# A change to a kernel

A Trainium2 kernel in raw Bass. Each change is traced through the code before it is run; then its result is given, and at the end why.

## The inputs

From the reference program:

~~~python
kernel_name = 'mk_vit_tower_d1_tok_img2048_r4_e84625'
_drawn_inputs = setup_inputs
def setup_inputs(seed: int=0):
    np.random.seed(seed)
    _w = jnp.asarray
    def _rec_inputs():
        import jax
        import jax.numpy as jnp
        _rk = jax.random.key(seed)
        x = -0.00178296 + 0.498989 * jax.random.normal(jax.random.fold_in(_rk, 1), (32, 256, 64, 2), jnp.float32)
        return x
    x = _rec_inputs()
    def _L0_tok_setup():
        import jax, jax.numpy as jnp
        import numpy as np
        H, N, CCH, LLEN = (256, 64, 1, 512)
        key = jax.random.key(seed)
        k1, k2 = jax.random.split(key, 2)
        log_dt = jax.random.uniform(k1, (H,), jnp.float32, float(np.log(0.001)), float(np.log(0.1)))
        C = 0.5 * jax.random.normal(k2, (CCH, H, N, 2), jnp.float32)
        log_w_real = jnp.full((H, N), float(np.log(0.5)), jnp.float32)
        w_imag = jnp.broadcast_to(np.pi * jnp.arange(N, dtype=jnp.float32), (H, N)) + jnp.zeros((H, N), jnp.float32)
        return {'C': C, 'log_dt': log_dt, 'log_w_real': log_w_real, 'w_imag': w_imag, 'L': LLEN}
    _L0_tok_all = _L0_tok_setup()
    _L0_tok_in = {k: v for k, v in _L0_tok_all.items() if k in ('log_dt', 'log_w_real', 'w_imag')}
    del _L0_tok_all
    def _L0_attn_setup():
        import jax, jax.numpy as jnp
        import numpy as np
        key = jax.random.key(seed)
        B, C, N = (8, 64, 512)
        x = jax.random.normal(key, (B, C, N), dtype=jnp.float32)
        return {'x': x}
    _L0_attn_all = _L0_attn_setup()
    _L0_attn_in = {k: v for k, v in _L0_attn_all.items() if k in ()}
    del _L0_attn_all
    def _L0_ffn_setup():
        import jax, jax.numpy as jnp
        import numpy as np
        B, S, D, E, FF, TOPK = (4, 512, 512, 8, 128, 2)
        key = jax.random.key(seed)
        k0, k1, k2, k3, k4 = jax.random.split(key, 5)
        x = jax.random.normal(k0, (B, S, D), dtype=jnp.float32)
        router_w = jax.random.normal(k1, (E, D), dtype=jnp.float32) * 0.02
        w1 = jax.random.normal(k2, (E, D, FF), dtype=jnp.float32) * 0.02
        w2 = jax.random.normal(k3, (E, FF, D), dtype=jnp.float32) * 0.02
        w3 = jax.random.normal(k4, (E, D, FF), dtype=jnp.float32) * 0.02
        return {'x': x, 'router_w': router_w, 'w1': w1, 'w2': w2, 'w3': w3}
    _L0_ffn_all = _L0_ffn_setup()
    _L0_ffn_in = {k: v for k, v in _L0_ffn_all.items() if k in ('router_w', 'w1', 'w2', 'w3')}
    del _L0_ffn_all
    return {'x': x, 'L0_tok_log_dt': _L0_tok_in['log_dt'], 'L0_tok_log_w_real': _L0_tok_in['log_w_real'], 'L0_tok_w_imag': _L0_tok_in['w_imag'], 'L0_ffn_router_w': _L0_ffn_in['router_w'], 'L0_ffn_w1': _L0_ffn_in['w1'], 'L0_ffn_w2': _L0_ffn_in['w2'], 'L0_ffn_w3': _L0_ffn_in['w3']}
def setup_inputs(seed=0):
    import zlib
    import numpy as np
    out = dict(_drawn_inputs(seed))
    spreads = {'L0_tok_log_w_real': (-0.6931471824645996, 0.2)}
    factors = {'L0_ffn_router_w': 3.686, 'L0_ffn_w1': 3.312, 'L0_ffn_w2': 3.242, 'L0_ffn_w3': 3.251}
    for name, (base, spread) in spreads.items():
        noise = np.random.default_rng([zlib.crc32(name.encode()), seed]).standard_normal(out[name].shape)
        drawn = base * np.exp(spread * noise) if base else spread * noise
        out[name] = jnp.asarray(drawn.astype(out[name].dtype))
    for name, factor in factors.items():
        out[name] = (out[name] * factor).astype(out[name].dtype)
    return out
~~~

## The kernel

This version passes the check below. Parts that the changes do not touch are left out, as marked.

~~~python
import math
import concourse.bass as bass
from concourse import mybir
from contextlib import ExitStack
F32 = mybir.dt.float32
BF16 = mybir.dt.bfloat16
F16 = mybir.dt.float16
I32 = mybir.dt.int32
U32 = mybir.dt.uint32
ALU = mybir.AluOpType
ACT = mybir.ActivationFunctionType
AX_X = mybir.AxisListType.X
P = 128
FINE = 128
FINE_LO = 16
EPS = 1e-5
DMA = 16
TURN = 6.2831850
HALF_TURN = 3.1415925
ROUND = 12582912.0
LOG2E = 1.0 / math.log(2.0)
TWO_PI = 2.0 * math.pi
LN2_PARTS = (0.693359375, math.log(2.0) - 0.693359375)
TWO_PI_PARTS = (6.28125, 1.9340515136718750e-3, TWO_PI - 6.28125 - 1.9340515136718750e-3)
TAYLOR = [1.0 / math.factorial(k) for k in range(7, 0, -1)]
HALVINGS = 6
EXPM1_LOW = -32.0
GROUP = 8
class Chain:
    def __init__(self, engine, semaphore, start=0):
        self.engine, self.semaphore, self.start, self.count = engine, semaphore, start, 0
    def step(self, instruction, held=None):
        self.count += 1
        instruction.then_inc(self.semaphore, 1)
        self.engine.wait_ge(self.semaphore, self.start + self.count)
        if held is not None:
            self.engine.sem_inc(held, 1)
def transpose(nc, out, in_, ident, start=True, stop=True):
    return nc.tensor.matmul(out, in_, ident, is_transpose=True, start=start, stop=stop, skip_group_check=True)
def build_tables(nc, D, T, sem):
    H = D["log_dt"].shape[0]
    N = D["w_imag"].shape[0]
    M = T["coarse_a"].shape[1] + 1
    POWERS = [a0 for a0 in range(FINE_LO)] + [FINE_LO * a1 for a1 in range(FINE // FINE_LO)] \
        + [FINE * m for m in range(1, M)]
    HI0 = FINE_LO
    CO0 = HI0 + FINE // FINE_LO
    ALL = len(POWERS)
    inputs_here = sem("inputs_here")
    consts_set = sem("consts_set")
    pool_chain = sem("pool_chain")
    v_chain = sem("v_chain")
    re_ready = sem("re_ready")
    angle_ready = sem("angle_ready")
    decay_ready = sem("decay_ready")
    lo_turns = sem("lo_turns")
    hi_turns = sem("hi_turns")
    sines_ready = sem("sines_ready")
    waves_ready = sem("waves_ready")
    abs_ready = sem("abs_ready")
    hi_scaled = sem("hi_scaled")
    with nc.Block() as block:
        @block.sync
        def _(sp):
            sp.dma_start(T["logs"][:, 0:H],
                         D["log_dt"].rearrange("(a h) -> a h", a=1).to_broadcast([P, H])).then_inc(inputs_here, DMA)
            for half in range(2):
                rows = slice(half * N, (half + 1) * N)
                sp.dma_start(T["w_imag"][rows, :], D["w_imag"][:, :]).then_inc(inputs_here, DMA)
                sp.dma_start(T["decay"][rows, :], D["log_w_real"][:, :]).then_inc(inputs_here, DMA)
            sp.dma_start(T["router_t"][:], D["router_t"].rearrange("(k p) e -> p k e", p=P)).then_inc(inputs_here, DMA)
        @block.gpsimd
        def _(pool):
            G = nc.gpsimd
            chain = Chain(pool, pool_chain)
            chain.step(G.memset(T["ident"][:], 0.0))
            chain.step(G.affine_select(out=T["ident"][:], in_=T["ident"][:], compare_op=ALU.not_equal, fill=1.0,
                                       base=0, pattern=[[-1, P]], channel_multiplier=1))
            chain.step(G.iota(T["ids_int"][:], pattern=[[1, T["expert_ids"].shape[1]]], base=0, channel_multiplier=0))
            G.tensor_copy(T["ident_b"][:], T["ident"][:]).then_inc(consts_set, 1)
            G.tensor_copy(T["ident16"][:], T["ident"][:]).then_inc(consts_set, 1)
            pool.wait_ge(inputs_here, 6 * DMA)
            rest = T["router_t"][:]
            for part in range(3):
                now = T["router_parts"][:, :, part, :]
                chain.step(G.tensor_copy(now, rest))
                if part < 2:
                    chain.step(G.tensor_tensor(rest, rest, now, ALU.subtract))
            G.tensor_copy(T["expert_ids"][:], T["ids_int"][:]).then_inc(consts_set, 1)
            G.memset(T["minus_half"][:], -0.5).then_inc(consts_set, 1)
            G.memset(T["quarter"][:], 0.5 * HALF_TURN).then_inc(consts_set, 1)
            pool.wait_ge(waves_ready, 1)
            hi = slice(HI0, CO0)
            G.tensor_tensor(T["cosine"][:, hi, :], T["cosine"][:, hi, :], T["size"][:, hi, :], ALU.mult)
            G.tensor_tensor(T["frac"][:, hi, :], T["frac"][:, hi, :], T["size"][:, hi, :], ALU.mult).then_inc(hi_scaled, 1)
            co = slice(CO0, ALL)
            G.tensor_tensor(T["coarse_a"][:], T["cosine"][:, co, :], T["size"][:, co, :], ALU.mult)
            G.tensor_tensor(T["coarse_b"][:], T["frac"][:, co, :], T["size"][:, co, :], ALU.mult).then_inc(consts_set, 1)
            pool.wait_ge(consts_set, 6)
            G.tensor_scalar(T["coarse_b"][0:N, :, :], T["coarse_b"][0:N, :, :], -1.0, None, ALU.mult)
            pool.wait_ge(waves_ready, 2)
            G.tensor_tensor(T["lo_cos"][:], T["cosine"][:, 0:FINE_LO, :], T["size"][:, 0:FINE_LO, :], ALU.mult)\
                .then_inc(consts_set, 1)
        @block.vector
        def _(dve):
            V = nc.vector
            step = Chain(dve, v_chain).step
            def horner(q, r):
                step(V.tensor_scalar(q, r, TAYLOR[0], None, ALU.mult))
                for c in TAYLOR[1:]:
                    step(V.scalar_tensor_tensor(out=q, in0=q, scalar=c, in1=r, op0=ALU.add, op1=ALU.mult))
            dve.wait_ge(inputs_here, 6 * DMA)
            x, k, r, dt, ki = (T[n][:] for n in ("logs", "k", "r", "dt", "ki"))
            step(V.tensor_scalar(k, x, LOG2E, ROUND, ALU.mult, ALU.add))
            step(V.tensor_scalar(k, k, ROUND, -126.0, ALU.subtract, ALU.max))
            step(V.tensor_scalar(k, k, 127.0, None, ALU.min))
            step(V.scalar_tensor_tensor(out=r, in0=k, scalar=-LN2_PARTS[0], in1=x, op0=ALU.mult, op1=ALU.add))
            step(V.scalar_tensor_tensor(out=r, in0=k, scalar=-LN2_PARTS[1], in1=r, op0=ALU.mult, op1=ALU.add))
# ... lines 119 to 121 left out
            step(V.scalar_tensor_tensor(out=dt, in0=dt, scalar=1.0, in1=ki.bitcast(F32), op0=ALU.add, op1=ALU.mult))
            re, im, wi, decay, rad, turns = (T[n][:] for n in ("re", "im", "w_imag", "decay", "rad", "turns"))
            step(V.tensor_tensor(im, wi, dt, ALU.mult))
            step(V.tensor_scalar(k, im, 1.0 / TWO_PI, ROUND, ALU.mult, ALU.add))
# ... lines 126 to 141 left out
                    last = V.scalar_tensor_tensor(out=T["frac"][:, i, :], in0=turns, scalar=float(POWERS[i]),
                                                  in1=T["whole"][:, i, :], op0=ALU.mult, op1=ALU.subtract)
# ... lines 144 to 161 left out
            step(V.tensor_tensor(t, er, decay, ALU.mult))
            step(V.tensor_tensor(gr, gr, t, ALU.subtract))
            step(V.tensor_tensor(gi, ei, decay, ALU.mult))
            step(V.tensor_tensor(t, er, wi, ALU.mult))
            step(V.tensor_tensor(gi, gi, t, ALU.add))
            lo, hi = slice(0, N), slice(N, P)
            vr, vi = T["vr"], T["vi"]
            step(V.scalar_tensor_tensor(out=vr[lo, :], in0=gr[lo, :], scalar=2.0, in1=d[lo, :], op0=ALU.mult, op1=ALU.mult))
            step(V.scalar_tensor_tensor(out=vi[lo, :], in0=gi[lo, :], scalar=-2.0, in1=d[lo, :], op0=ALU.mult, op1=ALU.mult))
            step(V.scalar_tensor_tensor(out=vr[hi, :], in0=gi[hi, :], scalar=2.0, in1=d[hi, :], op0=ALU.mult, op1=ALU.mult))
            step(V.scalar_tensor_tensor(out=vi[hi, :], in0=gr[hi, :], scalar=2.0, in1=d[hi, :], op0=ALU.mult, op1=ALU.mult))
            dve.wait_ge(waves_ready, 2)
            step(V.tensor_tensor(T["lo_sin"][:], T["frac"][:, 0:HI0, :], T["size"][:, 0:HI0, :], ALU.mult))
            dve.wait_ge(hi_scaled, 1)
            a, b, u = T["hi_a"][:], T["hi_b"][:], T["size"][:, HI0:CO0, :]
            co, si = T["cosine"][:, HI0:CO0, :], T["frac"][:, HI0:CO0, :]
            vrb = vr[:].unsqueeze(1).to_broadcast([P, CO0 - HI0, H])
            vib = vi[:].unsqueeze(1).to_broadcast([P, CO0 - HI0, H])
            step(V.tensor_tensor(a, co, vrb, ALU.mult))
            step(V.tensor_tensor(u, si, vib, ALU.mult))
            step(V.tensor_tensor(a, a, u, ALU.subtract))
            step(V.tensor_tensor(b, co, vib, ALU.mult))
            step(V.tensor_tensor(u, si, vrb, ALU.mult))
            step(V.scalar_tensor_tensor(out=b, in0=b, scalar=-1.0, in1=u, op0=ALU.mult, op1=ALU.subtract))
        @block.scalar
        def _(act):
            S = nc.scalar
            act.wait_ge(inputs_here, 6 * DMA)
            S.activation(T["decay"][:], T["decay"][:], ACT.Exp).then_inc(decay_ready, 1)
            act.wait_ge(re_ready, 1)
            for i in range(ALL):
                S.activation(T["size"][:, i, :], T["re"][:], ACT.Exp, scale=float(POWERS[i]))
            act.wait_ge(angle_ready, 1)
            S.activation(T["s"][:], T["rad"][:], ACT.Sin)
            S.activation(T["sh"][:], T["rad"][:], ACT.Sin, scale=0.5).then_inc(sines_ready, 1)
            act.wait_ge(consts_set, 5)
            for n, (turns, part) in enumerate(((hi_turns, slice(HI0, ALL)), (lo_turns, slice(0, HI0)))):
                act.wait_ge(turns, 1)
                S.activation(T["cosine"][:, part, :], T["frac"][:, part, :], ACT.Abs).then_inc(abs_ready, 1)
                act.wait_ge(abs_ready, n + 1)
                S.activation(T["frac"][:, part, :], T["frac"][:, part, :], ACT.Sin, scale=TURN)
                S.activation(T["cosine"][:, part, :], T["cosine"][:, part, :], ACT.Sin, scale=-TURN,
                             bias=T["quarter"][:, 0:1]).then_inc(waves_ready, 1)
def mix_tokens(nc, D, T, W, PS, sem):
    H = D["log_dt"].shape[0]
    N = D["w_imag"].shape[0]
    M = T["coarse_a"].shape[1] + 1
    B = D["c"].shape[3]
    GROUPS = H // GROUP
    HALF = GROUP // 2
    A1 = FINE // FINE_LO
    c_here = [sem(f"c_here{p}") for p in range(2)]
    c_copied = sem("c_copied")
    q_part_ready = sem("q_part_ready")
    p_part_ready = sem("p_part_ready")
    q_first = sem("q_first")
    p_first = sem("p_first")
    q_ready = sem("q_ready")
# ... lines 220 to 222 left out
    def c_count(g, p):
        return (g - p) * 2 * DMA + 4 * DMA
    def fine(table, q):
        return T[table][:, :, bass.ds(q * HALF, HALF)].rearrange("p a h -> p h a")
    def low(table, q):
        return fine(table, q).unsqueeze(2).to_broadcast([P, HALF, A1, FINE_LO])
    def high(table, q):
        return fine(table, q).unsqueeze(3).to_broadcast([P, HALF, A1, FINE_LO])
    def coarse(table, g):
        return T[table][:, :, bass.ds(g * GROUP, GROUP)].unsqueeze(3).to_broadcast([P, M - 1, GROUP, B])
    def over_steps(c):
        return c.unsqueeze(1).to_broadcast([P, M - 1, GROUP, B])
    with nc.Block() as block:
        @block.sync
        def _(sp):
            def load(g, p):
                for half in range(2):
                    rows = slice(half * N, (half + 1) * N)
                    for exchanged in range(2):
                        sp.dma_start(W["c"][p][rows, exchanged, :, :], D["c"][half ^ exchanged, :, bass.ds(g * GROUP, GROUP), :]).then_inc(c_here[p], DMA)
            load(0, 0)
            load(1, 1)
            with sp.Fori(1, GROUPS // 2) as i:
                for p in range(2):
                    for readers in (p_first, p_part_ready, c_copied):
                        sp.wait_ge(readers, 2 * i + p - 1)
                    load(2 * i + p, p)
        @block.gpsimd
        def _(pool):
            G = nc.gpsimd
            def p_part(g, p, first):
                pool.wait_ge(c_here[p], c_count(g, p))
                if not first:
                    pool.wait_ge(p_ready, g)
                G.tensor_tensor(W["p_part"][:], coarse("coarse_b", g), over_steps(W["c"][p][:, 1, :, :]), ALU.mult)\
                    .then_inc(p_part_ready, 1)
            def q_parts(g, first):
                for s in range(2):
                    q = 2 * g + s
                    if not first:
                        pool.wait_ge(q_ready, q - 1)
                    G.tensor_tensor(W["q_part"][s][:], high("hi_b", q), low("lo_sin", q), ALU.mult)\
                        .then_inc(q_part_ready, 1)
            p_part(0, 0, True)
            q_parts(0, True)
            with pool.Fori(0, GROUPS // 2 - 1) as i:
                for p in range(2):
                    p_part(2 * i + p + 1, 1 - p, False)
                    q_parts(2 * i + p + 1, False)
            p_part(GROUPS - 1, 1, False)
            q_parts(GROUPS - 1, False)
        @block.scalar
        def _(act):
            S = nc.scalar
            def copy_c(g, p, first):
                act.wait_ge(c_here[p], c_count(g, p))
                if not first:
                    act.wait_ge(products_ready, 2 * (g - 1))
                S.activation(W["p"][p][:, 0, :, :], W["c"][p][:, 0, :, :], ACT.Copy).then_inc(c_copied, 1)
            def store(g, p):
                for s in range(2):
                    q = 2 * g + s
                    act.wait_ge(products_ready, q + 1)
                    S.activation(T["h_t"][:, :, :, bass.ds(q * HALF, HALF)].rearrange("a b m h -> a h m b"),
                                 PS[2 * p + s][:].rearrange("a (h m b) -> a h m b", h=HALF, m=M), ACT.Copy)\
                        .then_inc(products_stored, 1)
            copy_c(0, 0, True)
            copy_c(1, 1, True)
            with act.Fori(0, GROUPS // 2 - 1) as i:
                for p in range(2):
                    store(2 * i + p, p)
                    copy_c(2 * i + p + 2, p, False)
            store(GROUPS - 2, 0)
            store(GROUPS - 1, 1)
        @block.vector
        def _(dve):
            V = nc.vector
            def group(g, p, first):
                def q_start(s):
                    q = 2 * g + s
                    if not first or p:
                        dve.wait_ge(products_ready, q - 1)
                    V.tensor_tensor(W["q"][s][:], high("hi_a", q), low("lo_cos", q), ALU.mult).then_inc(q_first, 1)
                def q_end(s):
                    q = 2 * g + s
                    dve.wait_ge(q_part_ready, q + 1)
                    dve.wait_ge(q_first, q + 1)
                    V.tensor_tensor(W["q"][s][:], W["q"][s][:], W["q_part"][s][:], ALU.add).then_inc(q_ready, 1)
                dve.wait_ge(c_here[p], c_count(g, p))
                V.tensor_tensor(W["p"][p][:, 1:M, :, :], coarse("coarse_a", g), over_steps(W["c"][p][:, 0, :, :]), ALU.mult)\
                    .then_inc(p_first, 1)
                q_start(0)
                dve.wait_ge(p_part_ready, g + 1)
                dve.wait_ge(p_first, g + 1)
                V.tensor_tensor(W["p"][p][:, 1:M, :, :], W["p"][p][:, 1:M, :, :], W["p_part"][:], ALU.add)\
                    .then_inc(p_ready, 1)
                q_end(0)
                q_start(1)
                q_end(1)
            group(0, 0, True)
            group(1, 1, True)
            with dve.Fori(1, GROUPS // 2) as i:
                for p in range(2):
                    group(2 * i + p, p, False)
        @block.tensor
        def _(pe):
            def group(g, p, first):
                pe.wait_ge(c_copied, g + 1)
                pe.wait_ge(p_ready, g + 1)
                for s in range(2):
                    q = 2 * g + s
                    pe.wait_ge(q_ready, q + 1)
                    if not first:
                        pe.wait_ge(products_stored, q - 3)
                    for h in range(HALF):
                        last = nc.tensor.matmul(PS[2 * p + s][:, h * P:(h + 1) * P],
                                                W["q"][s][:, h, :, :].rearrange("p a1 a0 -> p (a1 a0)"),
                                                W["p"][p][:, :, s * HALF + h, :], start=True, stop=True)
                    last.then_inc(products_ready, 1)
            group(0, 0, True)
            group(1, 1, True)
            with pe.Fori(1, GROUPS // 2) as i:
                for p in range(2):
                    group(2 * i + p, p, False)
def tower(nc, D, T, W, PS, sem, out):
    B = D["c"].shape[3]
    E = D["w1"].shape[0]
    L = D["w1"].shape[1]
    M = L // FINE
    HC = D["log_dt"].shape[0] // P
    LC = L // P
    HALF = E // 2
    A, F, G_BANK, O_BANK = PS[0:2], PS[2:6], PS[6], PS[7]
    turned16 = PS[6][:].bitcast(F16)
    turned_b = PS[6][:].bitcast(BF16)
    weights_here = sem("weights_here")
# ... lines 359 to 400 left out
    def row(b, c):
        return W["rows"][:, bass.ds(b, 1), c, :].rearrange("p o l -> p (o l)")
    def norms(b, n, c):
        if n == 0:
            return c + 1 if isinstance(b, int) and b == 0 else 2 * HC * b - HC + c + 1
        return 2 * HC * b + (HC if isinstance(b, int) and b == B - 1 else 2 * HC) + c + 1
    def run(engine, step):
        def at(t):
            have = lambda b: b if 0 <= b < B else None
            step(have(t), have(t - 1), have(t - 2), have(t + 1))
        for t in range(-1, 3):
            at(t)
        with engine.Fori(3, B - 1) as t:
            step(t, t - 1, t - 2, t + 1)
        for t in range(B - 1, B + 2):
            at(t)
    with nc.Block() as block:
        @block.sync
        def _(sp):
            def step(t, u, v, a):
                if a is not None:
                    sp.wait_ge(x_turned, HC * a)
                    sp.dma_start(W["h"][:], T["h_t"][:, bass.ds(a, 1), :, :].rearrange("a o m h -> a (o m) h"))\
                        .then_inc(h_here, DMA)
                for b, c in ((v, 1), (u, 0)):
                    if b is not None:
                        sp.wait_ge(result_ready, HC * b + c + 1)
                        sp.dma_start(out[bass.ds(b, 1), c * P:(c + 1) * P, :].rearrange("o p l -> (o p) l"),
                                     row(b, c)).then_inc(stored, DMA)
            run(sp, step)
            sp.wait_ge(stored, DMA * HC * B)
        @block.gpsimd
        def _(pool):
            G = nc.gpsimd
            for e in range(E):
                for w, name in enumerate(("w1", "w3")):
                    pool.dma_start(W["up"][:, :, e // HALF, w, (e % HALF) * P:(e % HALF + 1) * P],
                                   D[name][e, :, :].rearrange("(k p) f -> p k f", p=P)).then_inc(weights_here, DMA)
            pool.dma_start(W["down"][:], D["w2"].rearrange("e f d -> f e d")).then_inc(weights_here, DMA)
            def step(t, u, v, a):
                def norm(b, n, c):
                    count = norms(b, n, c)
                    scale = W["scale"][:, n, c:c + 1]
                    pool.wait_ge(moments_ready, count)
                    pool.sem_inc(pool_held, 1)
                    G.tensor_scalar(scale, W["moments"][:, n, c, 1:2], EPS, None, ALU.add).then_inc(scale_ready, 1)
                    pool.wait_ge(scale_ready, 2 * count - 1)
                    G.tensor_tensor(scale, scale, T["minus_half"][:], ALU.pow).then_inc(scale_ready, 1)
                    pool.wait_ge(scale_ready, 2 * count)
                    pool.sem_inc(pool_held, 1)
                    G.tensor_scalar(W["shift"][:, n, c:c + 1], W["moments"][:, n, c, 0:1], -1.0, scale,
                                    ALU.mult, ALU.mult).then_inc(norm_ready, 1)
                if a is not None:
                    for c in range(HC):
                        norm(a, 0, c)
                    for c in range(HC):
                        pool.wait_ge(x_hi_ready, HC * a + c + 1)
                        G.tensor_tensor(W["x_lo"][:, c, :], W["whole"][:, c, :], W["x_hi"][:, c, :], ALU.subtract)\
                            .then_inc(x_lo_ready, 1)
                if t is not None:
                    for c in range(HC):
                        norm(t, 1, c)
                    for c in range(HC):
                        pool.wait_ge(y_hi_ready, HC * t + c + 1)
                        G.tensor_tensor(W["y_lo"][:, c, :], W["whole"][:, c, :], W["y_hi"][:, c, :], ALU.subtract)\
                            .then_inc(y_lo_ready, 1)
            run(pool, step)
        @block.tensor
        def _(pe):
            mm = nc.tensor.matmul
            ident, ident16, ident_b = T["ident"][:], T["ident16"][:], T["ident_b"][:]
            def step(t, u, v, a):
# ... lines 473 to 487 left out
                def turn_probs(i):
                    pe.wait_ge(probs_ready, LC * t + i + 1)
                    if 1 <= i <= 2:
                        pe.wait_ge(p_lo_ready, LC * t + i)
                    for j in range(LC):
                        last = transpose(nc, A[i // 3][:, j * P:(j + 1) * P], W["probs"][:, i, j * P:(j + 1) * P],
                                         ident, start=(j == 0), stop=(j == LC - 1))
                    last.then_inc(probs_turned, 1)
                def turn_h(c):
                    if c == 0:
                        pe.wait_ge(h_here, DMA * (a + 1))
                    if t is not None:
                        pe.wait_ge(p_lo_ready, LC * t + c + 3)
                    for m in range(M):
                        last = transpose(nc, A[c][:, m * P:(m + 1) * P], W["h"][:, m, c * P:(c + 1) * P], ident,
                                         start=(m == 0), stop=(m == M - 1))
                    last.then_inc(x_turned, 1)
                def context(c):
                    if c == 0:
                        pe.wait_ge(p_lo_ready, LC * t + LC)
                    if a is not None:
                        pe.wait_ge(x_hi_ready, HC * a + c + 1)
                    for j in range(LC):
                        hi, lo = W["xt_hi"][:, c, j, :], W["xt_lo"][:, c, j, :]
                        mm(A[c][:], hi, W["p_hi"][:, j, :], start=(j == 0), stop=False)
                        mm(A[c][:], hi, W["p_lo"][:, j, :], start=False, stop=False)
                        last = mm(A[c][:], lo, W["p_hi"][:, j, :], start=False, stop=(j == LC - 1))
                    last.then_inc(context_ready, 1)
                def turn_x(part, n, ready, turned):
                    pe.wait_ge(ready, HC * a + HC)
                    if t is not None:
                        pe.wait_ge(h2_ready, HC * t + n + 1)
                    bank = A[n][:].bitcast(F16)
                    for c in range(HC):
                        for j in range(LC):
                            at = (c * LC + j) * P
                            last = transpose(nc, bank[:, at:at + P], W[part][:, c, j * P:(j + 1) * P], ident16)
                    last.then_inc(turned, 1)
# ... lines 526 to 537 left out
                def router(c):
                    pe.wait_ge((yt_dve, yt_act)[c], u + 1)
                    if c == 0 and not (isinstance(u, int) and u == 0):
                        pe.wait_ge(result_ready, HC * u - 1)
                    width = 3 * E
                    for n in range(2):
                        for k in range(LC):
                            last = mm(O_BANK[:, c * width:(c + 1) * width], W["yt"][:, c, n, k, :],
                                      T["router_parts"][:, k, :, :].rearrange("p s e -> p (s e)"),
                                      start=(n == 0 and k == 0), stop=(n == 1 and k == LC - 1))
                    if c == HC - 1:
                        last.then_inc(router_ready, 1)
                def up(c, half):
                    if isinstance(u, int) and u == 0:
                        pe.wait_ge(weights_here, DMA * (2 * E + 1))
                        if c == 1:
                            pe.wait_ge(hidden_ready, half + 1)
                    else:
                        pe.wait_ge(hidden_ready, 4 * u + 2 * c + half - 1)
                    for w in range(2):
                        for k in range(LC):
# ... lines 559 to 561 left out
                def turn_hidden(b, c, next_y):
                    pe.wait_ge(hidden_ready, 4 * b + 2 * c + 2)
                    if not (isinstance(b, int) and b == 0 and c == 0):
                        pe.wait_ge(hidden_t_ready, HC * b + c)
                    if next_y is not None:
                        pe.wait_ge(yt_act, next_y + 1)
                    for e in range(E):
                        last = transpose(nc, turned_b[:, e * P:(e + 1) * P], W["hidden"][:, c, e, :], ident_b)
                    last.then_inc(hidden_turned, 1)
                def down(b, c, next_router):
                    pe.wait_ge(hidden_t_ready, HC * b + c + 1)
                    if not (isinstance(b, int) and b == 0 and c == 0):
                        pe.wait_ge(result_ready, HC * b + c)
                    if next_router is not None:
                        pe.wait_ge(router_read, next_router + 1)
                    for e in range(E):
                        last = mm(O_BANK[:], W["hidden_t"][:, c, e, :], W["down"][:, e, :], start=(e == 0), stop=(e == E - 1))
                    last.then_inc(down_ready, 1)
# ... lines 580 to 627 left out
        def _(act):
            S = nc.scalar
            def step(t, u, v, a):
                def exp(i):
                    act.wait_ge(max_ready, LC * t + i + 1)
                    S.activation(W["probs"][:, i, :], A[min(i, 1)][:], ACT.Exp, bias=W["neg_max"][:, i:i + 1],
                                 accum_out=W["row_sum"][:, i:i + 1]).then_inc(exp_ready, 1)
                def copy_yt():
                    act.wait_ge(y_turned, HC * u + 2)
                    S.activation(W["yt"][:, 1, :, :, :], turned16.rearrange("l (n k t) -> l n k t", n=2, k=LC), ACT.Copy)\
                        .then_inc(yt_act, 1)
                def probs_hi(i):
                    act.wait_ge(probs_turned, LC * t + i + 1)
                    S.activation(W["p_hi"][:, :, i * P:(i + 1) * P],
                                 A[i // 3][:].rearrange("j (k i) -> j k i", k=LC), ACT.Copy).then_inc(p_hi_ready, 1)
                def silu(c, half):
                    act.wait_ge(up_ready, 4 * u + 2 * c + half + 1)
                    S.activation(W["silu"][:, half, :], F[2 * half][:], ACT.Silu).then_inc(silu_ready, 1)
                def keep_h(c):
                    act.wait_ge(moments_ready, norms(a, 0, c))
                    S.activation(row(a, c), A[c][:], ACT.Copy)
                def normalise(n, b, c, source, hi, ready):
                    act.wait_ge(norm_ready, norms(b, n, c))
                    for to in ("whole", hi):
                        last = S.activation(W[to][:, c, :], source, ACT.Identity, bias=W["shift"][:, n, c:c + 1],
                                            scale=W["scale"][:, n, c:c + 1])
                    last.then_inc(ready, 1)
# ... lines 655 to 662 left out
                if u is not None:
                    act.wait_ge(gap_ready, u + 1)
                    S.activation(W["gap_exp"][:], W["gap"][:], ACT.Exp).then_inc(gap_exp_ready, 1)
                if t is not None:
# ... lines 667 to 688 left out
                if a is not None:
                    act.wait_ge(x_lo_turned, a + 1)
                    S.activation(W["xt_lo"][:], A[1][:].bitcast(F16).rearrange("j (c k n) -> j c k n", c=HC, k=LC),
                                 ACT.Copy).then_inc(xt_lo_ready, 1)
                if t is not None:
                    normalise(1, t, 1, row(t, 1), "y_hi", y_hi_ready)
            run(act, step)
        @block.vector
        def _(dve):
            V = nc.vector
            GATE_STEPS = 8
            def step(t, u, v, a):
                def moments(n, b, c, source):
                    V.bn_stats(W["stats"][:, c, :], source).then_inc(stats_ready, 1)
                    dve.wait_ge(stats_ready, norms(b, n, c))
                    dve.sem_inc(dve_held, 1)
                    V.bn_aggr(W["moments"][:, n, c, :], W["stats"][:, c, :]).then_inc(moments_ready, 1)
                def row_max(i):
                    dve.wait_ge(scores_ready, LC * t + i + 1)
                    V.tensor_reduce(W["neg_max"][:, i:i + 1], A[min(i, 1)][:], AX_X, ALU.max, negate=True)\
                        .then_inc(max_ready, 1)
                def divide(i):
                    dve.wait_ge(exp_ready, LC * t + i + 1)
                    V.reciprocal(W["row_inv"][:, i:i + 1], W["row_sum"][:, i:i + 1]).then_inc(att_chain, 1)
                    dve.wait_ge(att_chain, LC * t + i + 1)
                    V.tensor_scalar(W["probs"][:, i, :], W["probs"][:, i, :], W["row_inv"][:, i:i + 1], None, ALU.mult)\
                        .then_inc(probs_ready, 1)
                def probs_lo(i):
                    dve.wait_ge(p_hi_ready, LC * t + i + 1)
                    cols = slice(i * P, (i + 1) * P)
                    V.tensor_tensor(W["p_lo"][:, :, cols], A[i // 3][:].rearrange("j (k i) -> j k i", k=LC),
                                    W["p_hi"][:, :, cols], ALU.subtract).then_inc(p_lo_ready, 1)
                def copy_yt():
                    dve.wait_ge(y_turned, HC * u + 1)
                    V.tensor_copy(W["yt"][:, 0, :, :, :], turned16.rearrange("l (n k t) -> l n k t", n=2, k=LC))\
                        .then_inc(yt_dve, 1)
                def top_two():
# ... lines 726 to 731 left out
                    gates.step(V.max(W["top"][:, 1, :], W["logits"][:, 1, :]))
                    V.tensor_tensor(W["gap"][:], W["top"][:, :, 1], W["top"][:, :, 0], ALU.subtract).then_inc(gap_ready, 1)
                    V.max_index(W["index"][:, 0, :], W["top"][:, 0, :], W["logits"][:, 0, :])
                    gates.step(V.max_index(W["index"][:, 1, :], W["top"][:, 1, :], W["logits"][:, 1, :]))
                    gates.step(V.tensor_copy(W["index_f"][:], W["index"][:, :, 0:2]))
                def gate():
# ... lines 738 to 746 left out
                    gates.step(V.tensor_tensor(W["gates"][:], W["picked"][:, 0, :, :], W["picked"][:, 1, :, :], ALU.add))
                def hidden(c, half):
                    dve.wait_ge(silu_ready, 4 * u + 2 * c + half + 1)
                    for e in range(HALF):
                        last = V.scalar_tensor_tensor(
                            out=W["hidden"][:, c, half * HALF + e, :], in0=F[2 * half + 1][:, e * P:(e + 1) * P],
                            scalar=W["gates"][:, c, half * HALF + e:half * HALF + e + 1],
                            in1=W["silu"][:, half, e * P:(e + 1) * P], op0=ALU.mult, op1=ALU.mult)
                    last.then_inc(hidden_ready, 1)
                def copy_hidden(b, c):
                    dve.wait_ge(hidden_turned, HC * b + c + 1)
                    V.tensor_copy(W["hidden_t"][:, c, :, :], turned_b.rearrange("f (e n) -> f e n", e=E))\
                        .then_inc(hidden_t_ready, 1)
                def add_context(c):
                    dve.wait_ge(context_ready, HC * t + c + 1)
                    V.tensor_tensor(row(t, c), A[c][:], row(t, c), ALU.add).then_inc(h2_ready, 1)
                    dve.wait_ge(h2_ready, HC * t + c + 1)
                    dve.sem_inc(dve_held, 1)
                    moments(1, t, c, row(t, c))
                def result(b, c):
                    dve.wait_ge(down_ready, HC * b + c + 1)
                    V.tensor_tensor(row(b, c), O_BANK[:], row(b, c), ALU.add).then_inc(result_ready, 1)
# ... lines 769 to 822 left out
def build(nc, D, out):
    B, H, L = out.shape
    N = D["w_imag"].shape[0]
    E, LD, FF = D["w1"].shape
    M = L // FINE
    HC, LC = H // P, L // P
    assert 2 * N == P and FF == P and LD == L and M * B == P
    with ExitStack() as ctx:
        def sem(name):
            return ctx.enter_context(nc.semaphore(name))
        def tiles(stack, shapes):
            return {n: stack.enter_context(nc.sbuf_tensor(n, shape, dt)) for n, (shape, dt) in shapes.items()}
        T = tiles(ctx, {
# ... lines 836 to 840 left out
        PS = [ctx.enter_context(nc.psum_tensor(f"bank{i}", [P, 512], F32)) for i in range(8)]
        with ExitStack() as token_stack:
            HI = FINE // FINE_LO
            T.update(tiles(token_stack, {
                "lo_cos": ([P, FINE_LO, H], F32), "lo_sin": ([P, FINE_LO, H], F32),
                "hi_a": ([P, HI, H], F32), "hi_b": ([P, HI, H], F32),
                "coarse_a": ([P, M - 1, H], F32), "coarse_b": ([P, M - 1, H], F32), "quarter": ([P, 1], F32),
            }))
            flat = T["h_t"][:].rearrange("a b m h -> a (b m h)")
            at = 0
            S = dict(T)
            for n in ("logs", "k", "r", "dt", "ki", "w_imag", "decay", "re", "im", "rad", "turns", "y", "e", "s", "sh",
                      "er", "ei", "d", "t", "gr", "gi", "vr", "vi"):
                S[n] = flat[:, at:at + H]
                at += H
            powers = FINE_LO + HI + M - 1
            for n in ("whole", "frac", "size"):
                S[n] = flat[:, at:at + powers * H].rearrange("p (a h) -> p a h", a=powers)
                at += powers * H
            S["cosine"] = S["whole"]
            S["ki"] = S["ki"].bitcast(I32)
            S["ids_int"] = flat[:, at:at + E].bitcast(I32)
            build_tables(nc, D, S, sem)
            with ExitStack() as work_stack:
                W = {n: [work_stack.enter_context(nc.sbuf_tensor(f"{n}_{p}", shape, F32)) for p in range(2)]
                     for n, shape in (("q", [P, GROUP // 2, HI, FINE_LO]), ("q_part", [P, GROUP // 2, HI, FINE_LO]),
                                      ("p", [P, M, GROUP, B]), ("c", [P, 2, GROUP, B]))}
                W["p_part"] = work_stack.enter_context(nc.sbuf_tensor("p_part", [P, M - 1, GROUP, B], F32))
                mix_tokens(nc, D, T, W, PS, sem)
        with ExitStack() as tower_stack:
            W = tiles(tower_stack, {
                "up": ([P, LC, 2, 2, E // 2 * FF], BF16), "down": ([P, E, L], BF16), "h": ([P, M, H], F32),
                "whole": ([P, HC, L], F32), "x_hi": ([P, HC, L], F16), "x_lo": ([P, HC, L], F16),
                "xt_hi": ([P, HC, LC, P], F16), "xt_lo": ([P, HC, LC, P], F16),
                "probs": ([P, LC, L], F32), "p_hi": ([P, LC, L], F16), "p_lo": ([P, LC, L], F16),
                "y_hi": ([P, HC, L], F16), "y_lo": ([P, HC, L], F16),
                "yt": ([P, HC, 2, LC, P], F16), "silu": ([P, 2, 512], F32),
                "hidden": ([P, HC, E, FF], BF16), "hidden_t": ([P, HC, E, P], BF16),
                "stats": ([P, HC, 6], F32), "moments": ([P, 2, HC, 2], F32), "scale": ([P, 2, HC], F32),
                "shift": ([P, 2, HC], F32), "neg_max": ([P, LC], F32), "row_sum": ([P, LC], F32),
                "row_inv": ([P, LC], F32), "logits": ([P, HC, E], F32), "top": ([P, HC, 8], F32),
# ... lines 882 to 887 left out
_OUT = (32, 256, 512)
def kernel(**inputs):
# ... lines 890 to 904 left out
    D = {n: nc.dram_tensor(f"in_{n}", a.shape, _mybir.dt.from_np(a.dtype), kind="ExternalInput").ap()
         for n, a in laid.items()}
    out = nc.dram_tensor("out_0", _OUT, _mybir.dt.float32, kind="ExternalOutput").ap()
# ... lines 908 to 911 left out
~~~

## The check

Each version is built for the chip and then run in the instruction-level simulator with its race detector on. The run must end, and the outputs must be finite and agree with the reference within bounds. A version can fail by a data race, a semaphore race, a deadlock, NaN or inf, wrong values, a read of memory that it has not written, or a refusal by the build. The simulator fills memory that was never written with NaN and refuses most reads of bytes that still belong to an earlier tile.

## Change 1, to the kernel above

~~~diff
--- before.py
+++ after.py
@@ -37,7 +37,13 @@
             self.engine.sem_inc(held, 1)
 def transpose(nc, out, in_, ident, start=True, stop=True):
     return nc.tensor.matmul(out, in_, ident, is_transpose=True, start=start, stop=stop, skip_group_check=True)
-def build_tables(nc, D, T, sem):
+def load_c(sp, D, T, g, p, c_here):
+    N = D["w_imag"].shape[0]
+    for half in range(2):
+        for exchanged in range(2):
+            sp.dma_start(T["c"][p][half * N:(half + 1) * N, exchanged, :, :],
+                         D["c"][half ^ exchanged, :, bass.ds(g * GROUP, GROUP), :]).then_inc(c_here[p], DMA)
+def build_tables(nc, D, T, sem, c_here):
     H = D["log_dt"].shape[0]
     N = D["w_imag"].shape[0]
     M = T["coarse_a"].shape[1] + 1
@@ -46,6 +52,7 @@
     HI0 = FINE_LO
     CO0 = HI0 + FINE // FINE_LO
     ALL = len(POWERS)
+    LO_HALF = FINE_LO // 2
     inputs_here = sem("inputs_here")
     consts_set = sem("consts_set")
     pool_chain = sem("pool_chain")
@@ -58,6 +65,8 @@
     sines_ready = sem("sines_ready")
     waves_ready = sem("waves_ready")
     abs_ready = sem("abs_ready")
+    v_known = sem("v_known")
+    sin_v_ready = sem("sin_v_ready")
     hi_scaled = sem("hi_scaled")
     with nc.Block() as block:
         @block.sync
@@ -69,6 +78,8 @@
                 sp.dma_start(T["w_imag"][rows, :], D["w_imag"][:, :]).then_inc(inputs_here, DMA)
                 sp.dma_start(T["decay"][rows, :], D["log_w_real"][:, :]).then_inc(inputs_here, DMA)
             sp.dma_start(T["router_t"][:], D["router_t"].rearrange("(k p) e -> p k e", p=P)).then_inc(inputs_here, DMA)
+            for g in range(2):
+                load_c(sp, D, T, g, g, c_here)
         @block.gpsimd
         def _(pool):
             G = nc.gpsimd
@@ -95,12 +106,14 @@
             G.tensor_tensor(T["frac"][:, hi, :], T["frac"][:, hi, :], T["size"][:, hi, :], ALU.mult).then_inc(hi_scaled, 1)
             co = slice(CO0, ALL)
             G.tensor_tensor(T["coarse_a"][:], T["cosine"][:, co, :], T["size"][:, co, :], ALU.mult)
-            G.tensor_tensor(T["coarse_b"][:], T["frac"][:, co, :], T["size"][:, co, :], ALU.mult).then_inc(consts_set, 1)
-            pool.wait_ge(consts_set, 6)
-            G.tensor_scalar(T["coarse_b"][0:N, :, :], T["coarse_b"][0:N, :, :], -1.0, None, ALU.mult)
+            G.tensor_tensor(T["coarse_b"][:], T["frac"][:, co, :], T["size"][:, co, :], ALU.mult)
+            pool.wait_ge(hi_scaled, 1)
+            pool.wait_ge(v_known, 1)
+            for to, v in (("sin_vi", "vi"), ("sin_vr", "vr")):
+                G.tensor_tensor(T[to], T["frac"][:, hi, :], T[v][:].unsqueeze(1).to_broadcast([P, CO0 - HI0, H]), ALU.mult)\
+                    .then_inc(sin_v_ready, 1)
             pool.wait_ge(waves_ready, 2)
-            G.tensor_tensor(T["lo_cos"][:], T["cosine"][:, 0:FINE_LO, :], T["size"][:, 0:FINE_LO, :], ALU.mult)\
-                .then_inc(consts_set, 1)
+            G.tensor_tensor(T["lo_cos"][:, 0:LO_HALF, :], T["cosine"][:, 0:LO_HALF, :], T["size"][:, 0:LO_HALF, :], ALU.mult)
         @block.vector
         def _(dve):
             V = nc.vector
@@ -109,6 +122,8 @@
                 step(V.tensor_scalar(q, r, TAYLOR[0], None, ALU.mult))
                 for c in TAYLOR[1:]:
                     step(V.scalar_tensor_tensor(out=q, in0=q, scalar=c, in1=r, op0=ALU.add, op1=ALU.mult))
+            V.memset(T["signed_turn"][0:N, :], -TURN).then_inc(consts_set, 1)
+            V.memset(T["signed_turn"][N:P, :], TURN).then_inc(consts_set, 1)
             dve.wait_ge(inputs_here, 6 * DMA)
             x, k, r, dt, ki = (T[n][:] for n in ("logs", "k", "r", "dt", "ki"))
             step(V.tensor_scalar(k, x, LOG2E, ROUND, ALU.mult, ALU.add))
@@ -170,19 +185,20 @@
             step(V.scalar_tensor_tensor(out=vi[lo, :], in0=gi[lo, :], scalar=-2.0, in1=d[lo, :], op0=ALU.mult, op1=ALU.mult))
             step(V.scalar_tensor_tensor(out=vr[hi, :], in0=gi[hi, :], scalar=2.0, in1=d[hi, :], op0=ALU.mult, op1=ALU.mult))
             step(V.scalar_tensor_tensor(out=vi[hi, :], in0=gr[hi, :], scalar=2.0, in1=d[hi, :], op0=ALU.mult, op1=ALU.mult))
+            V.sem_inc(v_known, 1)
             dve.wait_ge(waves_ready, 2)
             step(V.tensor_tensor(T["lo_sin"][:], T["frac"][:, 0:HI0, :], T["size"][:, 0:HI0, :], ALU.mult))
             dve.wait_ge(hi_scaled, 1)
-            a, b, u = T["hi_a"][:], T["hi_b"][:], T["size"][:, HI0:CO0, :]
-            co, si = T["cosine"][:, HI0:CO0, :], T["frac"][:, HI0:CO0, :]
-            vrb = vr[:].unsqueeze(1).to_broadcast([P, CO0 - HI0, H])
-            vib = vi[:].unsqueeze(1).to_broadcast([P, CO0 - HI0, H])
-            step(V.tensor_tensor(a, co, vrb, ALU.mult))
-            step(V.tensor_tensor(u, si, vib, ALU.mult))
-            step(V.tensor_tensor(a, a, u, ALU.subtract))
-            step(V.tensor_tensor(b, co, vib, ALU.mult))
-            step(V.tensor_tensor(u, si, vrb, ALU.mult))
-            step(V.scalar_tensor_tensor(out=b, in0=b, scalar=-1.0, in1=u, op0=ALU.mult, op1=ALU.subtract))
+            co = T["cosine"][:, HI0:CO0, :]
+            for to, v in (("hi_a", vr), ("hi_b", vi)):
+                step(V.tensor_tensor(T[to][:], co, v[:].unsqueeze(1).to_broadcast([P, CO0 - HI0, H]), ALU.mult))
+            dve.wait_ge(sin_v_ready, 1)
+            V.tensor_tensor(T["hi_a"][:], T["hi_a"][:], T["sin_vi"], ALU.subtract)
+            dve.wait_ge(sin_v_ready, 2)
+            V.scalar_tensor_tensor(out=T["hi_b"][:], in0=T["hi_b"][:], scalar=-1.0, in1=T["sin_vr"],
+                                   op0=ALU.mult, op1=ALU.subtract)
+            V.tensor_tensor(T["lo_cos"][:, LO_HALF:, :], T["cosine"][:, LO_HALF:FINE_LO, :],
+                            T["size"][:, LO_HALF:FINE_LO, :], ALU.mult)
         @block.scalar
         def _(act):
             S = nc.scalar
@@ -194,15 +210,18 @@
             act.wait_ge(angle_ready, 1)
             S.activation(T["s"][:], T["rad"][:], ACT.Sin)
             S.activation(T["sh"][:], T["rad"][:], ACT.Sin, scale=0.5).then_inc(sines_ready, 1)
-            act.wait_ge(consts_set, 5)
+            act.wait_ge(consts_set, 7)
             for n, (turns, part) in enumerate(((hi_turns, slice(HI0, ALL)), (lo_turns, slice(0, HI0)))):
                 act.wait_ge(turns, 1)
                 S.activation(T["cosine"][:, part, :], T["frac"][:, part, :], ACT.Abs).then_inc(abs_ready, 1)
                 act.wait_ge(abs_ready, n + 1)
-                S.activation(T["frac"][:, part, :], T["frac"][:, part, :], ACT.Sin, scale=TURN)
+                S.activation(T["frac"][:, part.start:min(part.stop, CO0), :], T["frac"][:, part.start:min(part.stop, CO0), :], ACT.Sin, scale=TURN)
+                if n == 0:
+                    S.activation(T["frac"][:, CO0:ALL, :], T["frac"][:, CO0:ALL, :], ACT.Sin,
+                                 scale=T["signed_turn"][:, 0:1])
                 S.activation(T["cosine"][:, part, :], T["cosine"][:, part, :], ACT.Sin, scale=-TURN,
                              bias=T["quarter"][:, 0:1]).then_inc(waves_ready, 1)
-def mix_tokens(nc, D, T, W, PS, sem):
+def mix_tokens(nc, D, T, W, PS, sem, c_here):
     H = D["log_dt"].shape[0]
     N = D["w_imag"].shape[0]
     M = T["coarse_a"].shape[1] + 1
@@ -210,7 +229,6 @@
     GROUPS = H // GROUP
     HALF = GROUP // 2
     A1 = FINE // FINE_LO
-    c_here = [sem(f"c_here{p}") for p in range(2)]
     c_copied = sem("c_copied")
     q_part_ready = sem("q_part_ready")
     p_part_ready = sem("p_part_ready")
@@ -235,18 +253,11 @@
     with nc.Block() as block:
         @block.sync
         def _(sp):
-            def load(g, p):
-                for half in range(2):
-                    rows = slice(half * N, (half + 1) * N)
-                    for exchanged in range(2):
-                        sp.dma_start(W["c"][p][rows, exchanged, :, :], D["c"][half ^ exchanged, :, bass.ds(g * GROUP, GROUP), :]).then_inc(c_here[p], DMA)
-            load(0, 0)
-            load(1, 1)
             with sp.Fori(1, GROUPS // 2) as i:
                 for p in range(2):
                     for readers in (p_first, p_part_ready, c_copied):
                         sp.wait_ge(readers, 2 * i + p - 1)
-                    load(2 * i + p, p)
+                    load_c(sp, D, T, 2 * i + p, p, c_here)
         @block.gpsimd
         def _(pool):
             G = nc.gpsimd
@@ -254,7 +265,7 @@
                 pool.wait_ge(c_here[p], c_count(g, p))
                 if not first:
                     pool.wait_ge(p_ready, g)
-                G.tensor_tensor(W["p_part"][:], coarse("coarse_b", g), over_steps(W["c"][p][:, 1, :, :]), ALU.mult)\
+                G.tensor_tensor(W["p_part"][:], coarse("coarse_b", g), over_steps(T["c"][p][:, 1, :, :]), ALU.mult)\
                     .then_inc(p_part_ready, 1)
             def q_parts(g, first):
                 for s in range(2):
@@ -278,7 +289,7 @@
                 act.wait_ge(c_here[p], c_count(g, p))
                 if not first:
                     act.wait_ge(products_ready, 2 * (g - 1))
-                S.activation(W["p"][p][:, 0, :, :], W["c"][p][:, 0, :, :], ACT.Copy).then_inc(c_copied, 1)
+                S.activation(W["p"][p][:, 0, :, :], T["c"][p][:, 0, :, :], ACT.Copy).then_inc(c_copied, 1)
             def store(g, p):
                 for s in range(2):
                     q = 2 * g + s
@@ -309,7 +320,7 @@
                     dve.wait_ge(q_first, q + 1)
                     V.tensor_tensor(W["q"][s][:], W["q"][s][:], W["q_part"][s][:], ALU.add).then_inc(q_ready, 1)
                 dve.wait_ge(c_here[p], c_count(g, p))
-                V.tensor_tensor(W["p"][p][:, 1:M, :, :], coarse("coarse_a", g), over_steps(W["c"][p][:, 0, :, :]), ALU.mult)\
+                V.tensor_tensor(W["p"][p][:, 1:M, :, :], coarse("coarse_a", g), over_steps(T["c"][p][:, 0, :, :]), ALU.mult)\
                     .then_inc(p_first, 1)
                 q_start(0)
                 dve.wait_ge(p_part_ready, g + 1)
@@ -432,11 +443,13 @@
         @block.gpsimd
         def _(pool):
             G = nc.gpsimd
-            for e in range(E):
-                for w, name in enumerate(("w1", "w3")):
-                    pool.dma_start(W["up"][:, :, e // HALF, w, (e % HALF) * P:(e % HALF + 1) * P],
-                                   D[name][e, :, :].rearrange("(k p) f -> p k f", p=P)).then_inc(weights_here, DMA)
-            pool.dma_start(W["down"][:], D["w2"].rearrange("e f d -> f e d")).then_inc(weights_here, DMA)
+            def load_weights():
+                for half in range(2):
+                    for w, name in enumerate(("w1", "w3")):
+                        for e in range(half * HALF, (half + 1) * HALF):
+                            pool.dma_start(W["up"][:, :, half, w, (e % HALF) * P:(e % HALF + 1) * P],
+                                           D[name][e, :, :].rearrange("(k p) f -> p k f", p=P)).then_inc(weights_here, DMA)
+                pool.dma_start(W["down"][:], D["w2"].rearrange("e f d -> f e d")).then_inc(weights_here, DMA)
             def step(t, u, v, a):
                 def norm(b, n, c):
                     count = norms(b, n, c)
@@ -457,6 +470,8 @@
                         pool.wait_ge(x_hi_ready, HC * a + c + 1)
                         G.tensor_tensor(W["x_lo"][:, c, :], W["whole"][:, c, :], W["x_hi"][:, c, :], ALU.subtract)\
                             .then_inc(x_lo_ready, 1)
+                    if isinstance(a, int) and a == 0:
+                        load_weights()
                 if t is not None:
                     for c in range(HC):
                         norm(t, 1, c)
@@ -845,7 +860,10 @@
                 "lo_cos": ([P, FINE_LO, H], F32), "lo_sin": ([P, FINE_LO, H], F32),
                 "hi_a": ([P, HI, H], F32), "hi_b": ([P, HI, H], F32),
                 "coarse_a": ([P, M - 1, H], F32), "coarse_b": ([P, M - 1, H], F32), "quarter": ([P, 1], F32),
+                "signed_turn": ([P, 1], F32),
             }))
+            T["c"] = [token_stack.enter_context(nc.sbuf_tensor(f"c_{p}", [P, 2, GROUP, B], F32)) for p in range(2)]
+            c_here = [sem(f"c_here{p}") for p in range(2)]
             flat = T["h_t"][:].rearrange("a b m h -> a (b m h)")
             at = 0
             S = dict(T)
@@ -857,16 +875,19 @@
             for n in ("whole", "frac", "size"):
                 S[n] = flat[:, at:at + powers * H].rearrange("p (a h) -> p a h", a=powers)
                 at += powers * H
+            for n in ("sin_vi", "sin_vr"):
+                S[n] = flat[:, at:at + HI * H].rearrange("p (a h) -> p a h", a=HI)
+                at += HI * H
             S["cosine"] = S["whole"]
             S["ki"] = S["ki"].bitcast(I32)
             S["ids_int"] = flat[:, at:at + E].bitcast(I32)
-            build_tables(nc, D, S, sem)
+            build_tables(nc, D, S, sem, c_here)
             with ExitStack() as work_stack:
                 W = {n: [work_stack.enter_context(nc.sbuf_tensor(f"{n}_{p}", shape, F32)) for p in range(2)]
                      for n, shape in (("q", [P, GROUP // 2, HI, FINE_LO]), ("q_part", [P, GROUP // 2, HI, FINE_LO]),
-                                      ("p", [P, M, GROUP, B]), ("c", [P, 2, GROUP, B]))}
+                                      ("p", [P, M, GROUP, B]))}
                 W["p_part"] = work_stack.enter_context(nc.sbuf_tensor("p_part", [P, M - 1, GROUP, B], F32))
-                mix_tokens(nc, D, T, W, PS, sem)
+                mix_tokens(nc, D, T, W, PS, sem, c_here)
         with ExitStack() as tower_stack:
             W = tiles(tower_stack, {
                 "up": ([P, LC, 2, 2, E // 2 * FF], BF16), "down": ([P, E, L], BF16), "h": ([P, M, H], F32),
~~~

### Trace

1. The hunks, in order.
- `load_c` becomes a module function writing `T["c"][p]` and raising `c_here[p]`; `build_tables` gains `c_here`.
- `LO_HALF = 8`; new semaphores `v_known`, `sin_v_ready`.
- Sync of the first block: loads c groups 0 and 1.
- Pool of the first block: `coarse_b` loses its increment and negation; `sin_vi`, `sin_vr` are new; `lo_cos` is written for indices 0:8 only, without an increment.
- Vector: memsets of `signed_turn` with `consts_set`; `v_known`; rewritten `hi_a`, `hi_b`; `lo_cos` 8:16.
- Scalar: waits for `consts_set` 7; `frac` Sin is split at `CO0`.
- `mix_tokens`: first loads removed, `W["c"]` becomes `T["c"]`.
- `tower`: weight DMAs move into `load_weights`, called in the step with `a == 0`.
- `build`: `signed_turn`, `T["c"]`, `c_here`, two areas of `flat`.

2. c loads. Does a name or count go missing? `T["c"]` is set before `S = dict(T)`, so both `build_tables` (S) and `mix_tokens` (T) hold it. The first block issues 4 DMAs of 16 on `c_here[0]` and 4 on `c_here[1]`. `c_count(0,0)` = 64, `c_count(1,1)` = 64, `c_count(2,0)` = 128, last `c_count(31,1)` = 1024. Loads for p=1 come from groups 1, 3, ..., 31: 16 loads × 64 = 1024. They agree. `inputs_here` still gets exactly 1 + 4 + 1 = 6 DMAs, since the c loads use another semaphore.

3. These DMAs may still be in flight when the first block ends. Does a reader run early? Pool, Scalar and Vector each do `wait_ge(c_here[p], c_count(g, p))` before touching `T["c"][p]`, and each waits for the full amount, which is the condition the Trainium skill (DMA page) gives for all data landed. Reloads keep their wait on `p_first`, `p_part_ready`, `c_copied` ≥ 2i+p-1: for g=2 that is 1, so group 0 has been read by all three. The buffers have no earlier writer. Closed.

4. `consts_set`. Pool increments: `ident_b`, `ident16`, `expert_ids`, `minus_half`, `quarter` = 5. Vector: two memsets = 2. The total is exactly 7, and Scalar waits for 7, so could any subset meet it? No: every increment is required. The Pool wait for 6 is gone with the sixth increment. The memsets precede every Vector wait, so they cannot be blocked. `signed_turn` is thus wholly written (0:64 by one memset, 64:128 by the other) before Scalar uses it.

5. Scalar loop. n=0, part 16:27: Abs into `cosine` 16:27, wait `abs_ready` 1, Sin on `frac` 16:24, then Sin on 24:27 with a [P,1] scale, then cosine with `waves_ready`. n=1, part 0:16: `min(16, 24)` = 16, so the whole part is covered and no coarse piece. The scale is a per-partition pointer, which the Trainium skill (ScalarE page) allows, per instruction. In value, |frac| ≤ 0.5 gives ±3.1415925 with either sign. sin(-x) on rows 0:64 equals the removed multiplication by -1; `frac` 24:27 is printed as being read afterwards only by the `coarse_b` product. The sign is preserved.

6. Flat space. 23 vectors × 256 = 5888; 3 × 27 × 256 = 20736; sum 26624. `sin_vi` 26624–28672, `sin_vr` 28672–30720, `ids_int` 30720–30728. `h_t` holds 32 × 4 × 256 = 32768 elements. No overlap, no overrun.

7. Pool to Vector. Can `sin_vi` read `frac` or `vi` too soon? `frac` hi is scaled by the instruction that raises `hi_scaled`, and Pool itself waits for it. `vi` and `vr` are written by four `step` calls, each waiting on `v_chain`; only then does `V.sem_inc(v_known, 1)` run. A sequencer increment would say nothing about an engine instruction in flight, but here the preceding wait covers the last write. Pool's `wait_ge(v_known, 1)` closes it. No later line writes `vr` or `vi`.

8. Is there a cycle? Pool waits for `v_known`, before which Vector's printed lines need `inputs_here`. Parts of that chain are left out (lines 126–161). Scalar's waves need Vector's turns and constants, and Pool issues its constants before the new wait. After `v_known`, Vector waits for `waves_ready` 2 (Scalar, which does not wait for the new Pool work), `hi_scaled` (raised before Pool's `v_known` wait), and `sin_v_ready`. No printed edge runs back.

9. Vector tail. `hi_a` = co·vr and `hi_b` = co·vi are each stepped, so their in-place updates read finished data. `sin_v_ready` 1 follows `sin_vi`, 2 follows `sin_vr`, both from Pool in that issue order with each instruction's completion spanning all cores. The results are co·vr − si·vi and −co·vi − si·vr, as before. Old scratch `u` in `size` is no longer written.

10. `lo_cos`: Pool writes 0:8, Vector 8:16, both after `waves_ready` 2. These are disjoint bytes and read-shared inputs. The last three Vector results carry no increment; does the next block see them? The passing code needs block ends to finish engine work: the tower's first `h` DMA waits `x_turned` ≥ 0 only, yet it reads `h_t` that Scalar's final unwaited stores wrote. Pool's `lo_cos` likewise crossed with no waiter. The same block end covers Vector here, and `coarse_a`, `coarse_b` from Pool.

11. Weights. `load_weights` runs where `a` is the int 0, which is `at(-1)` alone; in the Fori `a` is not an int. DMAs: 2 halves × 2 names × 4 experts = 16, plus `down`, outside the half loop: 17 × 16 = 272. PE waits `DMA * (2 * E + 1)` = 272 at u=0, i.e. t=1. Slots: e=5 gives half 1, columns 128:256, as `e // HALF` did. Pool reaches the call after `x_hi_ready` 2, needing only image 0's moments and normalisation, none of which depends on weights. The cast to BF16 remains on Pool, the engine the skill requires for it.

12. SBUF, since the token phase is near full. Token tensors: 131072 + 32768 + 16384 + 6144 + 4 = 186372 bytes. Work: 4096 + 4096 + 8192 + 3072 = 19456. c: 4096. Sum 209924 of about 212,800, plus constants whose shapes are left out (about 1.3 KB from the identities and router pieces named). `c` only moves between stacks; growth is 4 bytes plus padding, against roughly 1.4 KB free. It fits on the printed figures.

13. Weighing: no fault found. The riskiest new access is Pool's read of `vi`/`vr` for `sin_vi`/`sin_vr`, closed by the `v_chain` wait before `V.sem_inc(v_known, 1)` and `pool.wait_ge(v_known, 1)`. Remaining doubt lies in c DMAs crossing a block end and in left-out table lines. The forecast is a pass.

Verdict before the run: it passes the check (chance of passing: 87 in 100).

### Result

The version passed the check.

## Why change 1 passed

A near version failed with a data race:

~~~text
RaceCondition: Single-core race (core 0)
READ(h_t) without proper synchronization with prior op WRITE(h_t) which is Pool instruction #20, but this READ is only synchronized with Pool instructions through #18.
Prior Instruction I-94 :  PL TensorTensor out=[dt.float32@h_t_set+16896:[[32768, 128], [1, 2048]]] in=[dt.float32@h_t_set+16896:[[32768, 128], [1, 2048]], dt.float32@h_t_set+23808:[[32768, 128], [1, 2048]]] op=AluOpType.mult  update:S[hi_scaled]++1
[cut]
~~~

From that version to this one:

~~~diff
--- before.py
+++ after.py
@@ -108,4 +108,5 @@
             G.tensor_tensor(T["coarse_a"][:], T["cosine"][:, co, :], T["size"][:, co, :], ALU.mult)
             G.tensor_tensor(T["coarse_b"][:], T["frac"][:, co, :], T["size"][:, co, :], ALU.mult)
+            pool.wait_ge(hi_scaled, 1)
             pool.wait_ge(v_known, 1)
             for to, v in (("sin_vi", "vi"), ("sin_vr", "vr")):
~~~

The easiest place to break is Pool reading its own result. `T["frac"][:, hi, :]` is scaled in place and raises `hi_scaled`; later Pool multiplies those bytes into `sin_vi` and `sin_vr`. In the old code only Vector did those products, behind `dve.wait_ge(hi_scaled, 1)`. The change moves the read to Pool, so Pool needs the same wait: `pool.wait_ge(hi_scaled, 1)`.

The near version lacks only that line. Its message names a Pool write at `h_t_set+16896`, 2048 elements, with `update:S[hi_scaled]`. `frac` begins at 5888 + 6912 = 12800, and 16 × 256 further is 16896, so this is the scaling. The reader is cut off; in the printed code only the `sin_vi` and `sin_vr` products read those bytes after the scaling, and the added wait stands before both, so it is one of them. `v_known` orders Vector's `vr` and `vi`, not Pool's write.

The deciding rule comes from the message and the one added line: within this block the read counts as ordered only through a wait that covers the write, or an explicit drain, even on the same engine. The Trainium skill's GPSIMD page asks for such a wait where another core wrote the partitions; here both operands start at partition 0, so each core rereads its own partitions. Harm of the near version on a chip is unclear, not run.

The trace in hindsight. The forecast was right. Step 7 decided it: it asked whether `sin_vi` reads `frac` too soon and closed that with Pool's own wait on `hi_scaled`, the line missing from the near version. Step 13 ranked the `vi`/`vr` read as riskiest, while the near run broke on the `frac` read beside it. Step 8 rested on left-out table lines, step 12 on unprinted constant shapes, and step 10 inferred from the passing code that block ends finish engine work. The pass settles these doubts for the checker: no deadlock, the space fits, and neither c loads crossing a block end nor the unsignalled last Vector writes are reported. It settles nothing about the chip.

To carry over. When work moves to the engine that produced its input, check that this engine itself waits on the producer's semaphore, or drains, before rereading the bytes in the same block; here a wait on another operand's semaphore (`v_known`), or one that stays on the former reader, does not cover it in this checker.
